# A change to a kernel

A Trainium2 kernel in raw Bass. Each change is traced through the code before it is run; then its result is given, and at the end why.

## The inputs

From the reference program:

~~~python
kernel_name = 'mk_macaron_d1_jaxref_r8_0da64a'
_drawn_inputs = setup_inputs
def setup_inputs(seed: int=0):
    np.random.seed(seed)
    _w = jnp.asarray
    def _L0_attn_setup():
        import jax, jax.numpy as jnp
        import numpy as np
        BATCH, SEQ, D_EMBED, N_HEADS, D_HEAD = (1, 256, 128, 16, 64)
        MASK_VAL = 10000000000.0
        key = jax.random.key(seed)
        ks = jax.random.split(key, 5)
        s = 1.0 / np.sqrt(D_EMBED).astype(np.float32)
        return {'x': jax.random.normal(ks[0], (BATCH, SEQ, D_EMBED), jnp.float32), 'W_Q': jax.random.normal(ks[1], (N_HEADS, D_HEAD, D_EMBED), jnp.float32) * s, 'W_K': jax.random.normal(ks[2], (N_HEADS, D_HEAD, D_EMBED), jnp.float32) * s, 'W_V': jax.random.normal(ks[3], (N_HEADS, D_HEAD, D_EMBED), jnp.float32) * s, 'W_O': jax.random.normal(ks[4], (N_HEADS, D_EMBED, D_HEAD), jnp.float32) * s}
    _L0_attn_in = _L0_attn_setup()
    def _L0_ffn_setup():
        import jax, jax.numpy as jnp
        import numpy as np
        NEG_INF = jnp.float32(-1000000000.0)
        def _router(x, Wr, br, top_k=2):
            logits = jnp.einsum('bsd,de->bse', x, Wr) + br
            _, top_idx = jax.lax.top_k(logits, top_k)
            num_experts = logits.shape[-1]
            mask = jnp.any(top_idx[..., None] == jnp.arange(num_experts), axis=-2)
            sparse_logits = jnp.where(mask, logits, NEG_INF)
            weights = jax.nn.softmax(sparse_logits, axis=-1)
            return (weights, top_idx, mask)
        key = jax.random.key(seed)
        ks = jax.random.split(key, 8)
        B, S, D, E, H = (4, 256, 128, 8, 512)
        sd = 1.0 / np.sqrt(D)
        sh = 1.0 / np.sqrt(H)
        x = jax.random.normal(ks[0], (B, S, D), dtype=jnp.float32)
        Wr = jax.random.normal(ks[1], (D, E), dtype=jnp.float32) * sd
        br = jnp.zeros((E,), dtype=jnp.float32)
        W1 = jax.random.normal(ks[2], (E, D, H), dtype=jnp.float32) * sd
        b1 = jnp.zeros((E, H), dtype=jnp.float32)
        W2 = jax.random.normal(ks[3], (E, H, D), dtype=jnp.float32) * sh
        b2 = jnp.zeros((E, D), dtype=jnp.float32)
        return {'x': x, 'Wr': Wr, 'br': br, 'W1': W1, 'b1': b1, 'W2': W2, 'b2': b2}
    _L0_ffn_in = _L0_ffn_setup()
    _d = {'L0_attn_x': _L0_attn_in['x'], 'L0_attn_W_Q': _L0_attn_in['W_Q'], 'L0_attn_W_K': _L0_attn_in['W_K'], 'L0_attn_W_V': _L0_attn_in['W_V'], 'L0_attn_W_O': _L0_attn_in['W_O'], 'L0_ffn_Wr': _L0_ffn_in['Wr'], 'L0_ffn_br': _L0_ffn_in['br'], 'L0_ffn_W1': _L0_ffn_in['W1'], 'L0_ffn_b1': _L0_ffn_in['b1'], 'L0_ffn_W2': _L0_ffn_in['W2'], 'L0_ffn_b2': _L0_ffn_in['b2']}
    _x0 = _d['L0_attn_x']
    _d['L0_attn_x'] = jax.random.normal(jax.random.fold_in(jax.random.key(seed), 1), (8, 512, 128), dtype=_x0.dtype)
    del _x0
    return _d
def setup_inputs(seed=0):
    import zlib
    import numpy as np
    out = dict(_drawn_inputs(seed))
    spreads = {'L0_ffn_br': (0.0, 0.1), 'L0_ffn_b1': (0.0, 0.1), 'L0_ffn_b2': (0.0, 0.1)}
    factors = {}
    for name, (base, spread) in spreads.items():
        noise = np.random.default_rng([zlib.crc32(name.encode()), seed]).standard_normal(out[name].shape)
        drawn = base * np.exp(spread * noise) if base else spread * noise
        out[name] = jnp.asarray(drawn.astype(out[name].dtype))
    for name, factor in factors.items():
        out[name] = (out[name] * factor).astype(out[name].dtype)
    return out
~~~

## The kernel

This version passes the check below. Parts that the changes do not touch are left out, as marked.

~~~python
import concourse.bass as bass
from concourse import mybir
from contextlib import ExitStack
def macaron_block_kernel(
    nc: bass.Bass,
    x: bass.AP,
    w_q: bass.AP,
    w_k: bass.AP,
    w_v: bass.AP,
    w_o: bass.AP,
    w_r: bass.AP,
    b_r: bass.AP,
    w_1: bass.AP,
    b_1: bass.AP,
    w_2: bass.AP,
    b_2: bass.AP,
    out: bass.AP,
):
    fp32 = mybir.dt.float32
    fp32r = mybir.dt.float32r
    bf16 = mybir.dt.bfloat16
    i32 = mybir.dt.int32
    ALU = mybir.AluOpType
    ACT = mybir.ActivationFunctionType
    AX = mybir.AxisListType
    P = 128
    BATCH, SEQ, D = x.shape
    HEADS, DH, _ = w_q.shape
    TOKENS = BATCH * SEQ
    TILES = TOKENS // P
    QT = SEQ // P
    PAIRS = HEADS // 2
    STEPS = BATCH * PAIRS
    EXPERTS, _, HIDDEN = w_1.shape
    CHUNKS = HIDDEN // P
    TOP = 2
    SCALE = float(DH) ** -0.5
    EPS = 1e-5
    MASKED = -1e10
    R = 2
    TS = R * P
    ROW = D + 16
    TOK, BEST, GATE1, STEP = range(D, D + 4)
    NT = (TOP * TOKENS + EXPERTS * (TS - 1)) // TS
    def full_tiles(batches):
        return -(-(TOP * batches * SEQ - EXPERTS * (TS - 1)) // TS)
    UNITS = [(0, range(0, 3)), (0, range(3, BATCH)), *((1, range(b, b + 1)) for b in range(BATCH))]
    U1 = 2
    TABLES = [[(0, full_tiles(3), range(0, 3)), (full_tiles(3), full_tiles(5), range(3, 5)), (full_tiles(5), NT, range(5, BATCH))],
              [(0, full_tiles(6), range(0, 6)), (full_tiles(6), NT, range(6, BATCH))]]
    TURNS = [(TABLES[0][1][0], TABLES[0][2][0]), ()]
    FIRST_DONE = TABLES[0][2][0] + 2 * EXPERTS
    assert SEQ == 2 * TS and FIRST_DONE < NT
    XRING, WRING, YRING = 3, 3, 16
    BEHIND = 5
    assert NT % XRING == 0
    ctx = ExitStack()
    with ctx:
        def sb(name, shape, dt=fp32):
            return ctx.enter_context(nc.sbuf_tensor(name, shape, dt))
        def sem(name):
            return ctx.enter_context(nc.semaphore(name))
        ident = sb("ident", [P, P])
        causal = sb("causal", [P, SEQ])
        before_bf = sb("before_bf", [P, P], bf16)
        ones_bf = sb("ones_bf", [P, P], bf16)
        ones = sb("ones", [P, P])
        wq_hi, wk_hi, wv_hi = (sb(f"w{n}_hi", [D, PAIRS * P], fp32r) for n in "qkv")
        wq_lo, wk_lo, wv_lo = (sb(f"w{n}_lo", [D, PAIRS * P], fp32r) for n in "qkv")
        wo_t = sb("wo_t", [P, PAIRS * D])
        w2_sb = sb("w2_sb", [P, EXPERTS * CHUNKS * D])
# ... lines 72 to 80 left out
            def __init__(self, name, columns):
                self.columns, self.used = columns, 0
                self.t = sb(name, [P, columns])
            def __call__(self, columns):
                self.used += columns
                assert self.used <= self.columns
                return self.t[:, self.used - columns:self.used]
# ... lines 88 to 95 left out
        P_COL = [0, P, 3 * P, 6 * P]
        PT_COL = [0, 4 * P, 7 * P, 9 * P]
# ... lines 98 to 115 left out
        inv_dram = nc.dram_tensor("inv_dram", [2, 2, P, QT], fp32).ap()
# ... lines 117 to 125 left out
        WIDE = max(len(batches) for _, batches in UNITS) * QT
# ... lines 127 to 133 left out
        REGION = TOKENS + TS
        SPARE = EXPERTS * REGION
# ... lines 136 to 174 left out
        x_slots = [nc.dram_tensor(f"x_slots{f}", [SPARE + TS, ROW], fp32).ap() for f in range(2)]
        y_tiles = nc.dram_tensor("y_tiles", [NT * TS, D], fp32).ap()
        y_rows = nc.dram_tensor("y_rows", [TOP * TOKENS + NT * TS, D], fp32).ap()
        out_rows = out.rearrange("b s d -> (b s) d")
        x_rows = x.rearrange("b s d -> (b s) d")
        psum = ctx.enter_context(nc.psum_tensor("psum", [P, 8, 512], fp32))
        bank = [psum[:, i, :] for i in range(8)]
        X_PARTS = [slice(0, QT), slice(QT, 3 * QT), slice(3 * QT, TILES)]
# ... lines 183 to 188 left out
        wt_ps, wt_hi_ready, wt_lo_ready = sem("wt_ps"), sem("wt_hi_ready"), sem("wt_lo_ready")
        bias_ps, bias_ready = sem("bias_ps"), sem("bias_ready")
        chain = sem("chain")
        norm_ready = sem("norm_ready")
        xr_ready = sem("xr_ready")
        xrt_ps = sem("xrt_ps")
        xt_taken = sem("xt_taken")
        logits_ps = sem("logits_ps")
        logits_taken = sem("logits_taken")
        delta_ready = sem("delta_ready")
        exp_delta = sem("exp_delta")
        counts_ready = sem("counts_ready")
        places_ps = sem("places_ps")
        places_taken = sem("places_taken")
        routed = sem("routed")
        x_put = [[sem(f"x_put{f}_{b}") for b in range(BATCH)] for f in range(2)]
        there_ready = sem("there_ready")
        order_ps = sem("order_ps")
        hits_ready = sem("hits_ready")
        facts_ps = sem("facts_ps")
        tabled = sem("tabled")
        blanked = [sem(f"blanked{f}") for f in range(2)]
        xg_loaded = [sem(f"xg_loaded{i}") for i in range(XRING)]
        w1_loaded = [sem(f"w1_loaded{i}") for i in range(WRING)]
        xgt_ps = sem("xgt_ps")
        xg_hi_ready = sem("xg_hi_ready")
        xg_lo_ready = sem("xg_lo_ready")
        row_taken = sem("row_taken")
        w1_hi_ready = sem("w1_hi_ready")
        w1_lo_ready = sem("w1_lo_ready")
        up_ps = sem("up_ps")
# ... lines 220 to 253 left out
        o_added = sem("o_added")
        def wait(engine, semaphore, value):
            if value > 0:
                engine.wait_ge(semaphore, value)
        S_USES, PT_USES, PT_ACT, PT_DVE, V_PAIRS = 3, 6, 4, 2, 4
        def number_of(engine, table, n, most_it_can_be):
            _, values = nc.values_load_multi_w_load_instructions(
                table[0:1, n:n + 1], engines=[engine], min_val=0, max_val=most_it_can_be,
                skip_runtime_bounds_check_because="the table holds rows of x_slots, and experts clamped to the last")
            return values[0]
        def expert(engine, f, n):
            return number_of(engine, e_i[f], n, EXPERTS - 1)
        def starts_table(f, n):
            return n in [n0 for n0, _, _ in TABLES[f]]
        def table_of(f, n):
            return [n0 <= n < n1 for n0, n1, _ in TABLES[f]].index(True)
        def tables(f, t):
            return f * len(TABLES[0]) + t + 1
        def stored(n):
            return 16 * (n // YRING + 1)
        def last_in_place(j, tiles):
            return [n for n in range(tiles) if n % YRING == j][-1]
        def batch_rows(rows, b):
            return rows[b * SEQ:(b + 1) * SEQ, :].rearrange("(t p) d -> p t d", p=P)
        def unit_tiles(u):
            batches = UNITS[u][1]
            return slice(batches[0] * QT, (batches[-1] + 1) * QT)
        def rows_of(u):
            f, batches = UNITS[u]
            return xr1[batches[0] % 2] if f else xr0[:, unit_tiles(u), :]
        SCATTERED = 16 * TOP * QT
        def pair_cols(i):
            return slice(i % PAIRS * P, (i % PAIRS + 1) * P)
        LONG, SHORT = psum[:, 0:2, :], psum[:, 2:4, :]
        RING_A, RING_B, RING_C, O_BANK = bank[4:8]
        Q_BANK, K_BANK = bank[2:4]
        XT_BANK, AUX = bank[2], bank[3]
        WT_BANKS = [bank[0], bank[1], bank[2]]
        H_BANKS = [(bank[0], bank[1]), (bank[4], bank[5])]
        Y_BANKS = [bank[6], bank[7]]
        def score_tile(t):
            both = (LONG, LONG, SHORT, LONG)[t]
            col = P if t == 1 else 0
            return both[:, :, col:col + (t + 1) * P]
        def route_step(b):
            return 5 if b + 1 < BATCH else 4
        def counted(i):
            b, s = divmod(i, PAIRS)
            if s == 0 and b >= 2:
                return b - 2
            return BATCH - 2 if i == STEPS - 1 else None
        def weights_beside(g):
            return range(2 * (g - 3), 2 * (g - 2)) if 3 <= g < 7 else ()
        TURN_STEP, PUT_STEP, JOIN_STEP, TABLE_STEP = 4, 4, 5, 5
        def prob_tile(i, h, t):
            return probs[i % 2][h][:, P_COL[t]:P_COL[t] + (t + 1) * P]
        block = ctx.enter_context(nc.Block())
        @block.sync
        def _(sp):
            def blank_rows(f, row):
                rows = x_slots[f][bass.ds(row, TS), :].rearrange("(p r) d -> p (r d)", r=R)
                return sp.dma_start(rows, blank[:, :])
            x_tiles = x_rows.rearrange("(t p) d -> p t d", p=P)
            for i, part in enumerate(X_PARTS):
                sp.dma_start(xs[:, part, :], x_tiles[:, part, :]).then_inc(x_loaded[i], 16)
            sp.dma_start(wq_nat, w_q.rearrange("(j a) h e -> (a h) j e", a=2)).then_inc(w_loaded, 16)
            sp.dma_start(wk_nat, w_k.rearrange("(j a) h e -> (a h) j e", a=2)).then_inc(w_loaded, 16)
            sp.dma_start(wv_nat, w_v.rearrange("(j a) h e -> (a h) j e", a=2)).then_inc(w_loaded, 16)
            sp.dma_start(wo_nat, w_o.rearrange("a e h -> e a h")).then_inc(w_loaded, 16)
            sp.dma_start(b2_bc[:, :, :], b_2.rearrange("(o e) d -> o e d", o=1).broadcast_to([P, EXPERTS, D])).then_inc(w2_loaded, 16)
            sp.dma_start(w2_sb[:, :].rearrange("p (e d) -> p e d", d=D), w_2.rearrange("e (c p) d -> p (e c) d", p=P)).then_inc(w2_loaded, 16)
            sp.wait_ge(zeros_ready, 1)
            for f in range(2):
                blank_rows(f, SPARE).then_inc(blanked[f], 16)
            def blank_ends(f):
                _, values = nc.values_load_multi_w_load_instructions(
                    end_i[f][0:1, 0:EXPERTS], engines=[mybir.EngineType.SP], min_val=0, max_val=SPARE - TS,
                    skip_runtime_bounds_check_because="an expert's rows end a tile before its region's end at the latest")
                for row in values:
                    blank_rows(f, row).then_inc(blanked[f], 16)
                sp.wait_ge(blanked[f], 16 * (EXPERTS + 1))
            def load_tile(f, n):
                c = f * NT + n
                if starts_table(f, n):
                    sp.wait_ge(tabled, tables(f, table_of(f, n)))
                row = number_of(mybir.EngineType.SP, row_i[f], n, SPARE)
                e = expert(mybir.EngineType.SP, f, n)
                wait(sp, w1_lo_ready, c - WRING + 1)
                sp.dma_start(w1_raw[n % WRING][:, :], w_1[bass.ds(e, 1), :, :].rearrange("o d n -> (o d) n")).then_inc(w1_loaded[n % WRING], 16)
                if starts_table(f, n):
                    t = table_of(f, n)
                    if t == len(TABLES[f]) - 1:
                        blank_ends(f)
                    for b in TABLES[f][t][2]:
                        sp.wait_ge(x_put[f][b], SCATTERED)
                wait(sp, row_taken, c - XRING + 1)
                sp.dma_start(xg[n % XRING][:, :], x_slots[f][bass.ds(row, TS), :].rearrange("(p r) d -> p (r d)", r=R)).then_inc(xg_loaded[n % XRING], 16)
            def store_tile(n):
                sp.wait_ge(y_ready, n + 1)
                sp.dma_start(y_tiles[n * TS:(n + 1) * TS, :].rearrange("(p r) d -> p r d", r=R), y_sb[n % YRING][:, :, :]).then_inc(y_stored[n % YRING], 16)
            def spread_sums(i):
                par = i % 2
                sp.wait_ge(inv_ready, i + 1)
                sp.dma_start(inv_dram[par].rearrange("h q t -> q h t"), inv_sum[par][:, :, :]).then_inc(inv_stored, 16)
                sp.wait_ge(inv_stored, 16 * (i + 1))
                for h in range(2):
                    sp.dma_start(
                        inv_bc[par][h * DH:(h + 1) * DH, :, :],
                        inv_dram[par, h].rearrange("q (o t) -> o q t", o=1).broadcast_to([DH, P, QT]),
                    ).then_inc(inv_loaded[par], 16)
# ... lines 364 to 376 left out
            for j in range(YRING):
                sp.wait_ge(y_put[j], R * stored(last_in_place(j, NT)))
            for b in range(BATCH):
                for k in range(TOP):
                    sp.dma_start(ye[b][k], batch_rows(y_rows, k * BATCH + b)).then_inc(ye_loaded[b], 16)
            for b in range(BATCH):
                sp.wait_ge(combined, b + 1)
                sp.dma_start(batch_rows(out_rows, b), xs[:, b * QT:(b + 1) * QT, :]).then_inc(out_stored, 16)
            sp.wait_ge(out_stored, 16 * BATCH)
        @block.gpsimd
        def _(pool):
# ... lines 388 to 409 left out
                          allow_small_or_imprecise_dtypes=True)
            pool.iota(slot_no[:, :], pattern=[[1, R]], base=0, channel_multiplier=R,
                      allow_small_or_imprecise_dtypes=True)
            pool.iota(number[:, :], pattern=[[0, 1]], base=0, channel_multiplier=1)
            pool.iota(own_row[:, :], pattern=[[1, EXPERTS]], base=0, channel_multiplier=0,
                      allow_small_or_imprecise_dtypes=True)
            pool.iota(tile_no[:, :], pattern=[[1, NT]], base=0, channel_multiplier=0,
                      allow_small_or_imprecise_dtypes=True)
            pool.iota(behind[:, :, :], pattern=[[TS, NT], [1, R]], base=TOKENS, channel_multiplier=R,
                      allow_small_or_imprecise_dtypes=True).then_inc(const_ready, 1)
            pool.wait_ge(const_ready, 2)
            pool.tensor_scalar(behind[:, :, :], behind[:, :, :], 1.0 / TOKENS, None, ALU.mult)
            pool.tensor_scalar(slot_no[:, :], slot_no[:, :], 0.5, None, ALU.add)
            pool.affine_select(out=causal[:, SEQ - P:SEQ], in_=causal[:, SEQ - P:SEQ], compare_op=ALU.is_ge, fill=MASKED, base=0,
                               pattern=[[-1, P]], channel_multiplier=1).then_inc(const_ready, 1)
            def put(u, k, t):
                f = UNITS[u][0]
                at_tile = unit_tiles(u).start + t
                pool.indirect_dma_start(
                    out=x_slots[f][:, :], out_offset=bass.IndirectOffsetOnAxis(ap=slot[f][:, k, at_tile:at_tile + 1], axis=0),
                    in_=rows_of(u)[:, t, :], in_offset=None).then_inc(x_put[f][at_tile // QT], 16)
            def join(b):
                pool.wait_ge(ya_loaded[b % 2], SCATTERED * (b // 2 + 1))
                batch = xs[:, b * QT:(b + 1) * QT, :]
                pool.tensor_tensor(batch, batch, xa[b % 2], ALU.add).then_inc(first_added, 1)
                pool.wait_ge(first_added, b)
                pool.tensor_tensor(batch, batch, xc[b % 2], ALU.add).then_inc(joined, 1)
            def all_stored(tiles):
                for j in range(YRING):
                    pool.wait_ge(y_stored[j], stored(last_in_place(j, tiles)))
            def fetch(b, t, k, tiles):
                pool.indirect_dma_start(
                    out=(xa, xc)[k][b % 2][:, t, :], out_offset=None, in_=y_tiles[0:tiles * TS, :],
                    in_offset=bass.IndirectOffsetOnAxis(ap=y_at[:, k, b * QT + t:b * QT + t + 1], axis=0),
                ).then_inc(ya_loaded[b % 2], 16)
            def put_results(n):
                pool.wait_ge(y_ready, NT + n + 1)
                for r in range(R):
                    pool.indirect_dma_start(
                        out=y_rows[:, :], out_offset=bass.IndirectOffsetOnAxis(ap=y_tok[n % YRING][:, r:r + 1], axis=0),
                        in_=y_sb[n % YRING][:, r, :], in_offset=None).then_inc(y_put[n % YRING], 16)
            for u in range(U1):
                pool.wait_ge(routed, u + 1)
                for t in range(unit_tiles(u).stop - unit_tiles(u).start):
                    for k in range(TOP):
                        put(u, k, t)
            for b, tiles in ((0, FIRST_DONE), (1, NT)):
                all_stored(tiles)
                pool.wait_ge(found, b + 1)
                for t in range(QT):
                    for k in range(TOP):
                        fetch(b, t, k, tiles)
            for i in range(STEPS):
                b, s = divmod(i, PAIRS)
                pool.wait_ge(s_ps, S_USES * i + 1)
                if i == 0:
                    join(1)
                if s < QT and b + 2 < BATCH:
                    if s == 0:
                        pool.wait_ge(xat_ps, b + 1)
                        wait(pool, joined, b + 1)
                        pool.wait_ge(found, b + 3)
                    for k in range(TOP):
                        fetch(b + 2, s, k, NT)
                if s == JOIN_STEP and b + 2 < BATCH:
                    join(b + 2)
                first = PUT_STEP if b + 2 < BATCH else 1
                if b >= 2 and first <= s < first + QT:
                    pool.wait_ge(routed, U1 + b - 1)
                    for k in range(TOP):
                        put(U1 + b - 2, k, s - first)
            pool.wait_ge(routed, U1 + 7)
            for t in range(QT):
                for k in range(TOP):
                    put(U1 + 6, k, t)
            for n in range(NT):
                put_results(n)
                if n == 8:
                    pool.wait_ge(routed, U1 + 8)
                    for t in range(QT):
                        for k in range(TOP):
                            put(U1 + 7, k, t)
        @block.scalar
        def _(act):
            act.dma_start(wr_sb[:, :], w_r).then_inc(router_w_loaded, 16)
            act.dma_start(br_bc[:, :], b_r.rearrange("(o e) -> o e", o=1).broadcast_to([P, EXPERTS])).then_inc(router_w_loaded, 16)
            act.dma_start(b1_nat, b_1.rearrange("e (c p) -> (e c) p", p=P)).then_inc(router_w_loaded, 16)
            def normalise(g):
                for t in range(g * QT, (g + 1) * QT):
                    ins = act.activation(xr0[:, t, 0:D], xs[:, t, :], ACT.Identity, bias=shift[:, t:t + 1], scale=rstd[:, t:t + 1])
                ins.then_inc(xr_ready, 1)
            def take_rows(g, source):
                act.wait_ge(xrt_ps, g + 1)
                wait(act, logits_ps, g - 1)
                act.activation(xt[g % 2][:, :], source, ACT.Copy).then_inc(xt_taken, 1)
            def take_gates(u):
                act.wait_ge(delta_ready, u + 1)
                width = unit_tiles(u).stop - unit_tiles(u).start
                act.activation(e_delta[:, 0:width], delta[:, 0:width], ACT.Exp).then_inc(exp_delta, 1)
            def take_weights(n):
                act.wait_ge(wt_ps, n + 1)
                cols = slice(n % 2 * 512, (n % 2 + 1) * 512)
                dst = (wq_hi, wk_hi, wv_hi, wo_t)[n // 2]
                act.activation(dst[:, cols], WT_BANKS[n % 3], ACT.Copy, scale=SCALE if n < 2 else 1.0).then_inc(wt_hi_ready, 1)
            def prepare_bias():
                act.wait_ge(bias_ps, 1)
                act.activation(b1_t[:, :], bank[5][:, 0:EXPERTS * CHUNKS], ACT.Copy).then_inc(bias_ready, 1)
            def take_for_attention(b, source):
                act.wait_ge(xat_ps, b + 1)
                act.activation(xn_hi[b % 2][:, :], source, ACT.Copy).then_inc(xn_hi_ready, 1)
            def experts(f):
                def high_w(n):
                    c = f * NT + n
                    act.wait_ge(w1_loaded[n % WRING], 16 * (c // WRING + 1))
                    wait(act, up_ps, 2 * (c - 1))
                    act.activation(w1_hi[n % 2][:, :], w1_raw[n % WRING][:, :], ACT.Copy).then_inc(w1_hi_ready, 1)
                def high_x(n):
                    c = f * NT + n
                    act.wait_ge(xgt_ps, c + 1)
                    wait(act, up_ps, 2 * (c - 1))
                    act.activation(xg_hi[n % 2][:, :], XT_BANK[:, 0:TS], ACT.Copy).then_inc(xg_hi_ready, 1)
                def relu(n):
# ... lines 532 to 534 left out
                    e = expert(mybir.EngineType.Activation, f, n)
                    wait(act, y_ps, c - 1)
                    for k in range(CHUNKS):
                        if k % 2 == 0:
# ... lines 539 to 560 left out
            def take_q(i):
                act.wait_ge(qk_ps, 2 * i + 1)
                wait(act, s_ps, S_USES * (i - 1))
                act.activation(q_hi[i % 2][:, :], Q_BANK, ACT.Copy).then_inc(q_hi_ready, 1)
            def take_k(i):
                act.wait_ge(qk_ps, 2 * i + 2)
                act.activation(k_hi[i % 2][:, :], K_BANK, ACT.Copy).then_inc(k_hi_ready, 1)
            def take_v(c, ring):
                act.wait_ge(v_ps, c + 1)
                wait(act, z_ps, V_PAIRS * (c // QT - 1))
                act.activation(v_sb[c // QT % 2][:, c % QT, :], ring, ACT.Copy).then_inc(v_ready, 1)
            def exps(i, use, tiles):
                act.wait_ge(max_ready, S_USES * i + use + 1)
                for t in tiles:
                    for h in range(2):
                        ins = act.activation(prob_tile(i, h, t), prob_tile(i, h, t), ACT.Exp, scale=-1.0,
                                             bias=neg_max[i % 2][:, h, t:t + 1], accum_out=row_sum[i % 2][:, h, t:t + 1])
                ins.then_inc(exp_done, 1)
            def transposed(i, h):
                act.wait_ge(pt_ps, PT_USES * i + 3 * h + 1)
                wait(act, z_ps, i)
                act.activation(probs_t[h][:, 0:4 * P], RING_A, ACT.Copy).then_inc(pt_act, 1)
                act.wait_ge(pt_ps, PT_USES * i + 3 * h + 3)
                act.activation(probs_t[h][:, 8 * P:10 * P], RING_C[:, 0:2 * P], ACT.Copy).then_inc(pt_act, 1)
# ... lines 585 to 628 left out
        def _(dve):
            chained = [0]
            def mark(ins):
                chained[0] += 1
                ins.then_inc(chain, 1)
                return chained[0]
            def link(ins):
                dve.wait_ge(chain, mark(ins))
            def go_on(work, steps=1):
                for n, _ in enumerate(work):
                    if n + 1 == steps:
                        return
            def finish(work):
                for _ in work:
                    pass
            def chain_of(first, then):
                yield from first
                yield from then
            def measure(tokens, col):
                for n in range(tokens.shape[1]):
                    ins = dve.bn_stats(bn[:, col + n, :], tokens[:, n, :])
                    if n + 1 == tokens.shape[1]:
                        link(ins)
                    yield
# ... lines 653 to 681 left out
            def normalise(tokens, dst, col, ready):
                for n in range(tokens.shape[1]):
                    ins = dve.tensor_scalar(dst[:, n, 0:D], tokens[:, n, :], mean[:, col + n:col + n + 1],
                                            rstd[:, col + n:col + n + 1], ALU.subtract, ALU.mult)
                    if n % QT == QT - 1:
                        ins.then_inc(ready, 1)
                    yield
            def width(u):
                return unit_tiles(u).stop - unit_tiles(u).start
            def wide(per_token, u):
                return per_token.rearrange("p (t o) -> p t o", o=1).broadcast_to([P, width(u), EXPERTS])
            def per_expert(row, u):
                return row.rearrange("p (o e) -> p o e", o=1).broadcast_to([P, width(u), EXPERTS])
            def take_logits(u, source):
                w = width(u)
                dve.wait_ge(logits_ps, (UNITS[u][1][-1] + 1) + BATCH * UNITS[u][0])
                dve.tensor_tensor(logit[:, 0:w, :], source[:, 0:w * EXPERTS].rearrange("p (t e) -> p t e", e=EXPERTS),
                                  per_expert(br_bc[:, :], u), ALU.add).then_inc(logits_taken, 1)
# ... lines 700 to 703 left out
                def hottest(values, largest, best, hot_k):
                    link(dve.tensor_reduce(largest, values, AX.X, ALU.max))
                    yield
                    link(dve.tensor_tensor(eq[:, 0:w, :], values, wide(largest, u), ALU.is_equal))
                    yield
                    link(dve.tensor_tensor(eq[:, 0:w, :], eq[:, 0:w, :], per_expert(rank[:, :], u), ALU.mult))
                    yield
                    link(dve.tensor_reduce(best, eq[:, 0:w, :], AX.X, ALU.max))
                    yield
                    link(dve.tensor_tensor(hot_k, per_expert(rank[:, :], u), wide(best, u), ALU.is_equal))
                    yield
# ... lines 715 to 725 left out
            def place_rows(u, source):
# ... lines 727 to 753 left out
                yield
                dve.tensor_copy(slot[f][:, :, unit_tiles(u)], at_row[:, :, 0:w]).then_inc(routed, 1)
                yield
            def seek_tiles(f, t, ahead):
# ... lines 758 to 790 left out
            def write_table(f, t, source):
# ... lines 792 to 805 left out
                yield
                dve.tensor_scalar(e_i[f][:, cols], e_i[f][:, cols], float(EXPERTS - 1), None, ALU.min).then_inc(tabled, 1)
                yield
            def find_results(b):
                tiles = slice(b * QT, (b + 1) * QT)
                each = [P, TOP, QT, NT]
                def of_tiles(row):
                    return row.rearrange("p (o n) -> p o n", o=1).broadcast_to([P, TOP * QT, NT])
# ... lines 814 to 828 left out
            def find_all():
                for b in range(BATCH):
                    yield from find_results(b)
            def split_weights(n):
                cols = slice(n % 2 * 512, (n % 2 + 1) * 512)
                hi, lo = ((wq_hi, wq_lo), (wk_hi, wk_lo), (wv_hi, wv_lo))[n // 2]
                dve.wait_ge(wt_hi_ready, n + 1)
                dve.scalar_tensor_tensor(out=lo[:, cols], in0=WT_BANKS[n % 3], scalar=SCALE if n < 2 else 1.0,
                                         in1=hi[:, cols].bitcast(fp32), op0=ALU.mult, op1=ALU.subtract,
                                         ).then_inc(wt_lo_ready, 1)
            def experts(f):
                b2_done = {}
                def low_w(n):
                    c = f * NT + n
                    dve.wait_ge(w1_hi_ready, c + 1)
                    dve.tensor_tensor(w1_lo[n % 2][:, :], w1_raw[n % WRING][:, :], w1_hi[n % 2][:, :].bitcast(fp32),
                                      ALU.subtract).then_inc(w1_lo_ready, 1)
                def low_x(n):
                    c = f * NT + n
                    dve.wait_ge(xg_hi_ready, c + 1)
                    dve.tensor_tensor(xg_lo[n % 2][:, :], XT_BANK[:, 0:TS], xg_hi[n % 2][:, :].bitcast(fp32),
                                      ALU.subtract).then_inc(xg_lo_ready, 1)
# ... lines 851 to 881 left out
                def take_y(n):
                    c = f * NT + n
                    dve.wait_ge(y_ps, c + 1)
                    dve.wait_ge(chain, b2_done[n])
                    for r in range(R):
                        ins = dve.scalar_tensor_tensor(out=y_sb[n % YRING][:, r, :], in0=Y_BANKS[n % 2][:, r * D:(r + 1) * D],
                                                       scalar=gate[n % 4][:, r:r + 1], in1=b2g[n % 4][:, r, :],
                                                       op0=ALU.mult, op1=ALU.add)
                    ins.then_inc(y_ready, 1)
# ... lines 891 to 942 left out
            def split_for_attention(b):
                dve.wait_ge(xn_hi_ready, b + 1)
                dve.tensor_tensor(xn_lo[b % 2][:, :], RING_A, xn_hi[b % 2][:, :].bitcast(fp32),
                                  ALU.subtract).then_inc(xn_lo_ready, 1)
            def split_q(i):
                dve.wait_ge(q_hi_ready, i + 1)
                dve.tensor_tensor(q_lo[i % 2][:, :], Q_BANK, q_hi[i % 2][:, :].bitcast(fp32), ALU.subtract).then_inc(qk_lo_ready, 1)
            def split_k(i):
                dve.wait_ge(k_hi_ready, i + 1)
                dve.tensor_tensor(k_lo[i % 2][:, :], K_BANK, k_hi[i % 2][:, :].bitcast(fp32), ALU.subtract).then_inc(qk_lo_ready, 1)
            def maxima(i, use, tiles):
                dve.wait_ge(s_ps, S_USES * i + use + 1)
                wait(dve, exp_done, S_USES * (i - 1))
                wait(dve, pt_ps, PT_USES * (i - 1))
                for t in tiles:
                    for h in range(2):
                        ins = dve.tensor_tensor_reduce(out=prob_tile(i, h, t), in0=score_tile(t)[:, h, :], in1=causal[:, SEQ - (t + 1) * P:SEQ],
                                                       scale=-1.0, scalar=-2.0 * MASKED, op0=ALU.add, op1=ALU.min,
                                                       accum_out=neg_max[i % 2][:, h, t:t + 1])
                ins.then_inc(max_ready, 1)
            def invert(i):
                dve.wait_ge(exp_done, S_USES * (i + 1))
                wait(dve, inv_stored, 16 * (i - 1))
                dve.reciprocal(inv_sum[i % 2][:, :, :], row_sum[i % 2][:, :, :]).then_inc(inv_ready, 1)
            def transposed(i, h):
                dve.wait_ge(pt_ps, PT_USES * i + 3 * h + 2)
                wait(dve, z_ps, i)
                dve.tensor_copy(probs_t[h][:, 4 * P:8 * P], RING_B).then_inc(pt_dve, 1)
            def divide_by_sums(i):
                dve.wait_ge(z_ps, i + 1)
                dve.wait_ge(inv_loaded[i % 2], 32 * (i // 2 + 1))
                wait(dve, o_ps, i)
                dve.tensor_tensor(z_sb.rearrange("p (t q) -> p t q", t=QT), RING_C.rearrange("p (t q) -> p t q", t=QT),
                                  inv_bc[i % 2].rearrange("p q t -> p t q"), ALU.mult).then_inc(z_ready, 1)
            def batch_of(b):
                return xs[:, b * QT:(b + 1) * QT, :]
            def add_out(b):
                dve.wait_ge(o_ps, PAIRS * (b + 1))
                dve.tensor_tensor(batch_of(b), O_BANK.rearrange("p (t d) -> p t d", t=QT), batch_of(b), ALU.add).then_inc(o_added, 1)
                dve.wait_ge(o_added, b + 1)
            def second_rows(b, col):
                if b >= 2:
                    dve.wait_ge(x_put[1][b - 2], SCATTERED)
                yield from normalise(batch_of(b), xr1[b % 2], col, xr_ready)
            def last_unit():
                b = BATCH - 1
                yield from measure(batch_of(b), 0)
                yield from moments(slice(0, QT))
                yield from second_rows(b, 0)
            def next_measures(b):
                if b + 1 < BATCH:
                    dve.wait_ge(joined, b + 2)
                    yield from measure(batch_of(b + 1), 0)
            def norms(b):
                if b > 0:
                    yield from measure(batch_of(b - 1), QT)
                yield from moments(slice(0 if b + 1 < BATCH else QT, 2 * QT if b > 0 else QT))
                if b + 1 < BATCH:
                    yield from normalise(batch_of(b + 1), xa[(b + 1) % 2], 0, xa_ready)
                if b > 0:
                    yield from second_rows(b - 1, QT)
            def first_norm():
                dve.wait_ge(ya_loaded[0], SCATTERED)
                link(dve.tensor_tensor(batch_of(0), batch_of(0), xa[0], ALU.add))
                yield
                dve.tensor_tensor(batch_of(0), batch_of(0), xc[0], ALU.add).then_inc(joined, 1)
                dve.wait_ge(joined, 1)
                yield
                yield from measure(batch_of(0), 0)
                yield from moments(slice(0, QT))
                yield from normalise(batch_of(0), xa[0], 0, xa_ready)
# ... lines 1014 to 1068 left out
            def unit_moments(u):
                cols = unit_tiles(u)
                yield from moments(cols)
                dve.scalar_tensor_tensor(out=shift[:, cols], in0=mean[:, cols], scalar=-1.0, in1=rstd[:, cols],
                                         op0=ALU.mult, op1=ALU.mult).then_inc(norm_ready, 1)
                yield
            def part_measures(i):
                dve.wait_ge(x_loaded[i], 16)
                yield from measure(xs[:, X_PARTS[i], :], X_PARTS[i].start)
            def name_tiles():
                dve.tensor_scalar(its_expert[:, 0:1], number[:, :], EXPERTS - 1, None, ALU.bitwise_and)
                link(dve.tensor_scalar(its_expert[:, 1:2], number[:, :], 3, None, ALU.logical_shift_right))
                link(dve.tensor_copy(place_f[:, :], its_expert[:, :]))
                dve.tensor_scalar(own[:, :], own_row[:, :], place_f[:, 0:1], None, ALU.is_equal)
                dve.tensor_scalar(facts[:, 1:2], place_f[:, 0:1], -1.0, float(EXPERTS), ALU.mult, ALU.add)
                dve.tensor_scalar(begins[:, :], place_f[:, 0:1], float(REGION), None, ALU.mult)
                link(dve.tensor_scalar(place_f[:, 1:2], place_f[:, 1:2], float(TS), None, ALU.mult))
                link(dve.tensor_tensor(begins[:, :], begins[:, :], place_f[:, 1:2], ALU.add))
                link(dve.tensor_scalar(facts[:, 0:1], begins[:, :], -float(SPARE), None, ALU.add))
# ... lines 1088 to 1123 left out
        def _(pe):
            def transpose_rows(g, rows, dst):
                pe.wait_ge(xr_ready, g + 1)
                for t in range(QT):
                    ins = pe.transpose(dst[:, t * P:(t + 1) * P], rows[:, t, 0:D], ident[:, :])
                ins.then_inc(xrt_ps, 1)
            def logits(g, dst, col):
                pe.wait_ge(xt_taken, g + 1)
                for t in range(QT):
                    to = col + t * EXPERTS
                    ins = pe.matmul(dst[:, to:to + EXPERTS], xt[g % 2][:, t * P:(t + 1) * P], wr_sb[:, :], start=True, stop=True)
                ins.then_inc(logits_ps, 1)
# ... lines 1136 to 1152 left out
            def order_tiles(f, t, dst):
                pe.wait_ge(there_ready, tables(f, t))
                pe.matmul(dst[:, 0:1], before_bf[:, :], there_bf[:, :], start=True, stop=True).then_inc(order_ps, 1)
            def list_tiles(f, t, dst):
                pe.wait_ge(hits_ready, tables(f, t))
                pe.matmul(dst[:, 8:8 + 3 * NT], ones[:, :], hits[:, :, :].rearrange("p i n -> p (i n)"), start=True, stop=True).then_inc(facts_ps, 1)
            def prepare_bias():
                rows = EXPERTS * CHUNKS
                pe.transpose(bank[5][:, 0:rows], b1_nat, ident[0:rows, 0:rows]).then_inc(bias_ps, 1)
            def prepare_weights(n):
                pe.wait_ge(w_loaded, 64)
                wait(pe, wt_hi_ready, n - 2)
                wait(pe, wt_lo_ready, min(n - 2, 6))
                for a in range(4):
                    j = 4 * (n % 2) + a
                    rows = (wq_nat, wk_nat, wv_nat)[n // 2][:, j, :] if n < 6 else wo_nat[:, 2 * j:2 * j + 2, :].rearrange("e a h -> e (a h)")
                    ins = pe.transpose(WT_BANKS[n % 3][:, a * P:(a + 1) * P], rows, ident[:, :])
                ins.then_inc(wt_ps, 1)
            def split_matmul(dst, hi, lo, moving_hi, moving_lo):
                pe.matmul(dst, lo, moving_hi, start=True, stop=False)
                pe.matmul(dst, hi, moving_lo, start=False, stop=False)
                return pe.matmul(dst, hi, moving_hi, start=False, stop=True)
            def experts(f):
                def transpose_x(n):
                    c = f * NT + n
                    pe.wait_ge(xg_loaded[n % XRING], 16 * (c // XRING + 1))
                    wait(pe, xg_lo_ready, c)
                    for r in range(R):
                        ins = pe.transpose(XT_BANK[:, r * P:(r + 1) * P], xg[n % XRING][:, r * ROW:r * ROW + D], ident[:, :])
                    ins.then_inc(xgt_ps, 1)
                def up(n):
                    c = f * NT + n
                    pe.wait_ge(xg_lo_ready, c + 1)
                    pe.wait_ge(w1_lo_ready, c + 1)
                    wait(pe, h_ready, 2 * (c - 1))
                    for k in range(CHUNKS):
                        cols = slice(k * P, (k + 1) * P)
                        ins = split_matmul(H_BANKS[n % 2][k // 2][:, k % 2 * TS:(k % 2 + 1) * TS],
                                           w1_hi[n % 2][:, cols], w1_lo[n % 2][:, cols], xg_hi[n % 2][:, :], xg_lo[n % 2][:, :])
                        if k % 2 == 1:
                            ins.then_inc(up_ps, 1)
                def down(n, e):
                    c = f * NT + n
                    pe.wait_ge(h_ready, 2 * (c + 1))
                    wait(pe, y_ready, c - 1)
                    for r in range(R):
                        for k in range(CHUNKS):
                            ins = pe.matmul(Y_BANKS[n % 2][:, r * D:(r + 1) * D], h_t[n % 2][:, k, r * P:(r + 1) * P],
                                            w2_sb[:, bass.ds(e * (CHUNKS * D) + k * D, D)],
                                            start=(k == 0), stop=(k == CHUNKS - 1))
                    ins.then_inc(y_ps, 1)
                e = {}
                def know(n):
                    if starts_table(f, n):
                        pe.wait_ge(tabled, tables(f, table_of(f, n)))
                    e[n] = expert(mybir.EngineType.PE, f, n)
                transpose_x(0)
                know(0)
                for n in range(NT):
# ... lines 1212 to 1225 left out
                    if f == 1 and n == 7:
                        pe.wait_ge(logits_taken, U1 + 8)
                        count(U1 + 7, AUX)
                    if f == 1 and n == 10:
# ... lines 1230 to 1233 left out
            def project_qk(i):
                b = i // PAIRS
                pair = pair_cols(i)
                if i % PAIRS == 0:
                    pe.wait_ge(xn_lo_ready, b + 1)
                split_matmul(Q_BANK, wq_hi[:, pair], wq_lo[:, pair], xn_hi[b % 2][:, :], xn_lo[b % 2][:, :]).then_inc(qk_ps, 1)
                split_matmul(K_BANK, wk_hi[:, pair], wk_lo[:, pair], xn_hi[b % 2][:, :], xn_lo[b % 2][:, :]).then_inc(qk_ps, 1)
            def project_v(c, ring):
                first = c // V_PAIRS * V_PAIRS
                b = first // PAIRS
                if c % PAIRS == 0:
                    pe.wait_ge(xn_lo_ready, b + 1)
                rows = slice(c % QT * P, (c % QT + 1) * P)
                cols = slice(pair_cols(first).start, pair_cols(first).start + V_PAIRS * P)
                split_matmul(ring, xn_hi[b % 2][:, rows], xn_lo[b % 2][:, rows], wv_hi[:, cols], wv_lo[:, cols]).then_inc(v_ps, 1)
            def scores(i, t):
                tile = slice(t * P, (t + 1) * P)
                for n, (k, q) in enumerate(((k_lo, q_hi), (k_hi, q_lo), (k_hi, q_hi))):
                    k, q = k[i % 2], q[i % 2]
                    for h in range(2):
                        m = slice(h * DH, (h + 1) * DH)
                        ins = pe.matmul(score_tile(t)[:, h, :], k[m, tile], q[m, 0:(t + 1) * P], start=(n == 0), stop=(n == 2))
                return ins
            def transposes(i, h):
                src = probs[i % 2][h]
                def square(k, t):
                    return src[:, P_COL[t] + k * P:P_COL[t] + (k + 1) * P]
                wait(pe, pt_act, PT_ACT * i + 1 if h else 0)
                for t in range(QT):
                    ins = pe.transpose(RING_A[:, t * P:(t + 1) * P], square(0, t), ident[:, :])
                ins.then_inc(pt_ps, 1)
                wait(pe, pt_dve, PT_DVE * i + 1 if h else 0)
                for n, (k, t) in enumerate(((1, 1), (1, 2), (1, 3), (2, 2))):
                    ins = pe.transpose(RING_B[:, n * P:(n + 1) * P], square(k, t), ident[:, :])
                ins.then_inc(pt_ps, 1)
                wait(pe, pt_act, PT_ACT * i + 2 if h else 0)
                for n, (k, t) in enumerate(((2, 3), (3, 3))):
                    ins = pe.transpose(RING_C[:, n * P:(n + 1) * P], square(k, t), ident[:, :])
                ins.then_inc(pt_ps, 1)
            def attend(i):
                pe.wait_ge(v_ready, QT * (i // V_PAIRS + 1))
                pe.wait_ge(pt_act, PT_ACT * (i + 1))
                pe.wait_ge(pt_dve, PT_DVE * (i + 1))
                for k in range(QT):
                    for h in range(2):
                        m = slice(h * DH, (h + 1) * DH)
                        col = i % V_PAIRS * P + h * DH
                        ins = pe.matmul(RING_C[m, k * P:SEQ], v_sb[i // V_PAIRS % 2][:, k, col:col + DH],
                                        probs_t[h][:, PT_COL[k]:PT_COL[k] + SEQ - k * P], start=(k == 0), stop=(k == QT - 1))
                ins.then_inc(z_ps, 1)
            def project_out(i):
                pe.wait_ge(z_ready, i + 1)
                wait(pe, o_added, i // PAIRS)
                for t in range(QT):
                    ins = pe.matmul(O_BANK[:, t * D:(t + 1) * D], z_sb[:, t * P:(t + 1) * P], wo_t[:, pair_cols(i)],
                                    start=(i % PAIRS == 0 and t == 0), stop=(i % PAIRS == PAIRS - 1), skip_group_check=True)
                ins.then_inc(o_ps, 1)
            def attention():
                def turn_for_attention(b):
                    pe.wait_ge(xa_ready, b + 1)
                    for t in range(QT):
                        ins = pe.transpose(RING_A[:, t * P:(t + 1) * P], xa[b % 2][:, t, :], ident[:, :])
                    ins.then_inc(xat_ps, 1)
                def ring_a_taken(i):
# ... lines 1298 to 1302 left out
                    if b > 0 and s == route_step(b) + 1:
                        pe.wait_ge(logits_taken, U1 + b)
                    if counted(i) is not None:
                        pe.wait_ge(places_taken, U1 + counted(i) + 1)
                    if b == BATCH - 1 and s == TABLE_STEP:
                        pe.wait_ge(hits_ready, tables(1, 0))
# ... lines 1309 to 1318 left out
                for i in range(STEPS):
                    b, s = divmod(i, PAIRS)
                    wait(pe, max_ready, S_USES * i)
                    pe.wait_ge(qk_lo_ready, 2 * (i + 1))
                    scores(i, 3).then_inc(s_ps, 1)
                    scores(i, 2).then_inc(s_ps, 1)
                    if i > 0:
                        pe.wait_ge(v_ready, min(i + QT - 1, STEPS))
                        ring_a_taken(i - 1)
                        pe.wait_ge(exp_done, S_USES * i)
                        wait(pe, z_ready, i - 1)
                        transposes(i - 1, 0)
                    if i > 1:
# ... lines 1332 to 1337 left out
                    if i + QT - 1 < STEPS:
                        wait(pe, pt_dve, PT_DVE * i)
                        project_v(i + QT - 1, RING_B)
                    if i > 0:
# ... lines 1342 to 1368 left out
            for u in range(U1):
                batches = UNITS[u][1]
                wait(pe, logits_taken, u)
                for n, g in enumerate(batches):
                    wait(pe, xt_taken, g - 1)
                    transpose_rows(g, xr0[:, g * QT:(g + 1) * QT, :], bank[6 + g % 2])
                    for half in weights_beside(g):
# ... lines 1376 to 1380 left out
                for t in range(1 if u == 0 else 0):
                    order_tiles(0, t, bank[3])
                    list_tiles(0, t, bank[3])
            pe.wait_ge(logits_taken, U1)
            prepare_bias()
            for t in (1, 2):
# ... lines 1387 to 1389 left out
            pe.wait_ge(wt_lo_ready, 6)
            pe.wait_ge(places_taken, U1)
            pe.wait_ge(bias_ready, 1)
            pe.wait_ge(w2_loaded, 32)
# ... lines 1394 to 1399 left out
_INS = ["L0_attn_x", "L0_attn_W_Q", "L0_attn_W_K", "L0_attn_W_V", "L0_attn_W_O", "L0_ffn_Wr", "L0_ffn_br",
        "L0_ffn_W1", "L0_ffn_b1", "L0_ffn_W2", "L0_ffn_b2"]
_OUTS = [((8, 512, 128), "float32")]
def kernel(**inputs):
# ... lines 1404 to 1409 left out
    for name in _INS:
        a = _np.ascontiguousarray(inputs[name])
        arrays[f"in_{name}_dram"] = a
        args.append(nc.dram_tensor(f"in_{name}_dram", a.shape, _mybir.dt.from_np(a.dtype), kind="ExternalInput").ap())
    for i, (shape, dtype) in enumerate(_OUTS):
        dt = _mybir.dt.from_np(_np.dtype(dtype))
        args.append(nc.dram_tensor(f"out_{i}_dram", shape, dt, kind="ExternalOutput").ap())
# ... lines 1417 to 1420 left out
~~~

## The check

Each version is built for the chip and then run in the instruction-level simulator with its race detector on. The run must end, and the outputs must be finite and agree with the reference within bounds. A version can fail by a data race, a semaphore race, a deadlock, NaN or inf, wrong values, a read of memory that it has not written, or a refusal by the build. The simulator fills memory that was never written with NaN and refuses most reads of bytes that still belong to an earlier tile.

## Change 1, to the kernel above

~~~diff
--- before.py
+++ after.py
@@ -53,6 +53,7 @@
     assert SEQ == 2 * TS and FIRST_DONE < NT
     XRING, WRING, YRING = 3, 3, 16
     BEHIND = 5
+    UNDERWAY = 3
     assert NT % XRING == 0
     ctx = ExitStack()
     with ctx:
@@ -201,7 +202,8 @@
         places_ps = sem("places_ps")
         places_taken = sem("places_taken")
         routed = sem("routed")
-        x_put = [[sem(f"x_put{f}_{b}") for b in range(BATCH)] for f in range(2)]
+        x_lane = [sem(f"x_lane{i}") for i in range(UNDERWAY)]
+        x_put = [sem(f"x_put{b}") for b in range(BATCH)]
         there_ready = sem("there_ready")
         order_ps = sem("order_ps")
         hits_ready = sem("hits_ready")
@@ -344,8 +346,13 @@
                     t = table_of(f, n)
                     if t == len(TABLES[f]) - 1:
                         blank_ends(f)
-                    for b in TABLES[f][t][2]:
-                        sp.wait_ge(x_put[f][b], SCATTERED)
+                    if f == 0:
+                        puts = TOP * QT * TABLES[f][t][2].stop
+                        for j in range(UNDERWAY):
+                            sp.wait_ge(x_lane[j], 16 * len(range(j, puts, UNDERWAY)))
+                    else:
+                        for b in TABLES[f][t][2]:
+                            sp.wait_ge(x_put[b], SCATTERED)
                 wait(sp, row_taken, c - XRING + 1)
                 sp.dma_start(xg[n % XRING][:, :], x_slots[f][bass.ds(row, TS), :].rearrange("(p r) d -> p (r d)", r=R)).then_inc(xg_loaded[n % XRING], 16)
             def store_tile(n):
@@ -422,12 +429,12 @@
             pool.tensor_scalar(slot_no[:, :], slot_no[:, :], 0.5, None, ALU.add)
             pool.affine_select(out=causal[:, SEQ - P:SEQ], in_=causal[:, SEQ - P:SEQ], compare_op=ALU.is_ge, fill=MASKED, base=0,
                                pattern=[[-1, P]], channel_multiplier=1).then_inc(const_ready, 1)
-            def put(u, k, t):
+            def put(u, k, t, done):
                 f = UNITS[u][0]
                 at_tile = unit_tiles(u).start + t
                 pool.indirect_dma_start(
                     out=x_slots[f][:, :], out_offset=bass.IndirectOffsetOnAxis(ap=slot[f][:, k, at_tile:at_tile + 1], axis=0),
-                    in_=rows_of(u)[:, t, :], in_offset=None).then_inc(x_put[f][at_tile // QT], 16)
+                    in_=rows_of(u)[:, t, :], in_offset=None).then_inc(done, 16)
             def join(b):
                 pool.wait_ge(ya_loaded[b % 2], SCATTERED * (b // 2 + 1))
                 batch = xs[:, b * QT:(b + 1) * QT, :]
@@ -452,7 +459,9 @@
                 pool.wait_ge(routed, u + 1)
                 for t in range(unit_tiles(u).stop - unit_tiles(u).start):
                     for k in range(TOP):
-                        put(u, k, t)
+                        number_put = TOP * (unit_tiles(u).start + t) + k
+                        wait(pool, x_lane[number_put % UNDERWAY], 16 * (number_put // UNDERWAY))
+                        put(u, k, t, x_lane[number_put % UNDERWAY])
             for b, tiles in ((0, FIRST_DONE), (1, NT)):
                 all_stored(tiles)
                 pool.wait_ge(found, b + 1)
@@ -477,18 +486,18 @@
                 if b >= 2 and first <= s < first + QT:
                     pool.wait_ge(routed, U1 + b - 1)
                     for k in range(TOP):
-                        put(U1 + b - 2, k, s - first)
+                        put(U1 + b - 2, k, s - first, x_put[b - 2])
             pool.wait_ge(routed, U1 + 7)
             for t in range(QT):
                 for k in range(TOP):
-                    put(U1 + 6, k, t)
+                    put(U1 + 6, k, t, x_put[6])
             for n in range(NT):
                 put_results(n)
                 if n == 8:
                     pool.wait_ge(routed, U1 + 8)
                     for t in range(QT):
                         for k in range(TOP):
-                            put(U1 + 7, k, t)
+                            put(U1 + 7, k, t, x_put[7])
         @block.scalar
         def _(act):
             act.dma_start(wr_sb[:, :], w_r).then_inc(router_w_loaded, 16)
@@ -982,7 +991,7 @@
                 dve.wait_ge(o_added, b + 1)
             def second_rows(b, col):
                 if b >= 2:
-                    dve.wait_ge(x_put[1][b - 2], SCATTERED)
+                    dve.wait_ge(x_put[b - 2], SCATTERED)
                 yield from normalise(batch_of(b), xr1[b % 2], col, xr_ready)
             def last_unit():
                 b = BATCH - 1
~~~

### Trace

1. The diff, hunk by hunk.
 - `UNDERWAY = 3`, a Python constant.
 - Semaphores: `x_put` falls from a 2 x 8 grid to a list of 8; three `x_lane` semaphores appear.
 - SP `load_tile`: for `f == 0` the wait on each batch's `x_put[0][b]` becomes three lane waits; for `f == 1` it reads `x_put[b]`.
 - Pool `put`: a new parameter `done` names the semaphore incremented by 16.
 - Pool first-layer loop: a lane wait precedes each put, which increments that lane.
 - Three pool call sites for the second layer pass `x_put[b - 2]`, `x_put[6]`, `x_put[7]`.
 - DVE `second_rows`: `x_put[1][b - 2]` becomes `x_put[b - 2]`.
 No buffer, bank, shape or operand of an instruction changes.

2. Names and counts. `UNDERWAY` is set in the kernel body before the `sem` calls, so every closure sees it. Semaphores fall from 16 to 11. `number_put` shadows neither `number` (a tile) nor `number_of`. `wait(engine, semaphore, value)` is defined above the blocks and emits nothing for value 0.

3. Numbering of puts. `number_put = TOP * (unit_tiles(u).start + t) + k`, with QT = 4 and TOP = 2. Unit 0 holds batches 0 to 2, tiles 0 to 11, so numbers 0 to 23. Unit 1 starts at tile 12 and ends at 31, so numbers 24 to 63. The order is contiguous with no gap or repeat, and `U1 = 2` covers both units.

4. Pool's lane waits, by hand. Puts 0, 1, 2 have value 0 and go out unguarded, one on each lane. Put 3 waits lane 0 >= 16, which put 0 alone provides. Put 24 waits lane 0 >= 128; the earlier lane 0 puts are 0, 3, ..., 21, which is 8, giving exactly 128. Put 63 waits lane 0 >= 16 * 21 = 336; earlier puts 0 to 60 number 21. Put 62 on lane 2 waits 16 * 20 = 320, and puts 2 to 59 number 20. Each lane therefore has at most one put in flight.

5. Can increments of two puts mix in a lane and meet a wait early? The Trainium skill's DMA page warns that engines finish separately, so two DMAs in flight on one semaphore can fill a count before the first has landed. Here the second is issued on a lane only after the full count of the first, so 128 on lane 0 means that puts 0 to 21 of that lane have all landed. The sharing is closed by `wait(pool, x_lane[number_put % UNDERWAY], 16 * (number_put // UNDERWAY))`.

6. SP's values. `puts = TOP * QT * TABLES[f][t][2].stop`.
 - Table 0: stop 3, 24 puts; `len(range(j, 24, 3))` is 8 for each lane: 128 each.
 - Table 1: stop 5, 40 puts; lanes have 14, 13, 13: 224, 208, 208.
 - Table 2: stop 8, 64 puts; 22, 21, 21: 352, 336, 336.
 The totals match the increments issued, 64 in all. The waits cover every put from number 0, which is no less than the old per-batch waits, since batches are numbered in order.

7. Is SP's wait at 128 on lane 0 ambiguous because put 24 raises it to 144? Put 24's increments come only after pool itself has seen 128, so the 128th count belongs to put 21 on every schedule. At 224 the same holds: lane 0's 14th put is number 39, and number 42 waits for it. No wait can be met by different increments, and nothing clears a lane.

8. Does the data that SP reads have all its writers ordered? Table 0's loads read `x_slots[0]` after batches 0 to 2 have landed by the three lane values. Later puts, of batches 3 to 7, may still be writing while table 0 loads run, as the old per-batch waits also allowed; which rows each tile reads comes from `row_i`, written in left-out lines and unaltered. The blank writes still precede these waits through `blank_ends`, at the last table only. The set of completed scatters before any load is the same or larger.

9. The sources. A first-layer put reads `rows_of(u)[:, t, :]` and slot column `at_tile`, both guarded by `routed >= u + 1`, which still precedes the loop. No printed line waited on `x_put[0]` other than SP's, so no other reader of the row loses its ordering. Whether a left-out line names `x_put[...][...]` cannot be read; the diff lists no such line.

10. Second layer. `put(U1 + b - 2, ...)` belongs to `UNITS[U1 + b - 2]`, which is batch b - 2, so the old index `at_tile // QT` was b - 2. For U1 + 6 it was 6 and for U1 + 7 it was 7. Each batch receives 4 * 2 = 8 puts, 128 = `SCATTERED`. Batches 0 to 5 come from steps with b = 2 to 7: for b = 7, `first = 1`, steps 1 to 4, still four tiles. `f == 1` tables wait over `range(0, 6)` and `range(6, 8)`: all eight semaphores, each with its own increments. Since the first layer no longer touches `x_put`, no count from it leaks in.

11. DVE `second_rows(b)` overwrites `xr1[b % 2]` once `x_put[b - 2]` is 128, that is, once the scatter that reads that buffer has finished. Old and new name the same eight increments.

12. Could pool's new waits close a cycle? Pool now sits in the first-layer loop until scatters finish, instead of only queueing them. What a scatter needs is its own descriptors and data; each waited put was issued earlier on pool. No put depends on SP, DVE or PE after `routed`. `routed` for unit 1 comes from DVE, PE and ACT; the pool actions printed that it might need, the constants, lie before the loop. SP table 0 needs puts 0 to 23, of which the last three, 21 to 23, need only 18 to 20. After the loop `all_stored(FIRST_DONE)` waits for SP's stores, and SP by then can have all lanes. Puts 61, 62, 63 are issued without anyone waiting for them on pool, which SP's table 2 wait closes. The chain runs one way.

13. Weighing. The riskiest new access is SP's load from `x_slots[0]` after cumulative lane counts instead of per-batch ones; it holds because pool's wait keeps one put per lane in flight and `len(range(j, puts, UNDERWAY))` counts exactly that lane's puts. Legality is unchanged and no operand is new. The remaining doubt is the left-out lines and the builder. The forecast is a pass, with pool merely issuing the first scatters more slowly.

Verdict before the run: it passes the check (chance of passing: 92 in 100).

### Result

The version passed the check. It also gave the right result on a Trainium2 chip.

## Why change 1 passed

A near version failed with a semaphore race:

~~~text
SemaphoreRace: Pool (I-2093) waits for semaphore $126 x_put0_0 >= 16, which can be met by Pool (I-2084) (incremented it to 16) and also by Pool (I-2090) (incremented it to 48): on hardware the wait may pass after either.
~~~

From that version to this one (the hunks that bear on the fault; 3 others are left out):

~~~diff
--- before.py
+++ after.py
@@ -203,5 +203,6 @@
         places_taken = sem("places_taken")
         routed = sem("routed")
-        x_put = [[sem(f"x_put{f}_{b}") for b in range(BATCH)] for f in range(2)]
+        x_lane = [sem(f"x_lane{i}") for i in range(UNDERWAY)]
+        x_put = [sem(f"x_put{b}") for b in range(BATCH)]
         there_ready = sem("there_ready")
         order_ps = sem("order_ps")
@@ -346,6 +347,11 @@
                     if t == len(TABLES[f]) - 1:
                         blank_ends(f)
-                    for b in TABLES[f][t][2]:
-                        sp.wait_ge(x_put[f][b], SCATTERED)
+                    if f == 0:
+                        puts = TOP * QT * TABLES[f][t][2].stop
+                        for j in range(UNDERWAY):
+                            sp.wait_ge(x_lane[j], 16 * len(range(j, puts, UNDERWAY)))
+                    else:
+                        for b in TABLES[f][t][2]:
+                            sp.wait_ge(x_put[b], SCATTERED)
                 wait(sp, row_taken, c - XRING + 1)
                 sp.dma_start(xg[n % XRING][:, :], x_slots[f][bass.ds(row, TS), :].rearrange("(p r) d -> p (r d)", r=R)).then_inc(xg_loaded[n % XRING], 16)
@@ -424,10 +430,10 @@
             pool.affine_select(out=causal[:, SEQ - P:SEQ], in_=causal[:, SEQ - P:SEQ], compare_op=ALU.is_ge, fill=MASKED, base=0,
                                pattern=[[-1, P]], channel_multiplier=1).then_inc(const_ready, 1)
-            def put(u, k, t):
+            def put(u, k, t, done):
                 f = UNITS[u][0]
                 at_tile = unit_tiles(u).start + t
                 pool.indirect_dma_start(
                     out=x_slots[f][:, :], out_offset=bass.IndirectOffsetOnAxis(ap=slot[f][:, k, at_tile:at_tile + 1], axis=0),
-                    in_=rows_of(u)[:, t, :], in_offset=None).then_inc(x_put[f][at_tile // QT], 16)
+                    in_=rows_of(u)[:, t, :], in_offset=None).then_inc(done, 16)
             def join(b):
                 pool.wait_ge(ya_loaded[b % 2], SCATTERED * (b // 2 + 1))
@@ -454,8 +460,7 @@
                 for t in range(unit_tiles(u).stop - unit_tiles(u).start):
                     for k in range(TOP):
-                        earlier = TOP * (unit_tiles(u).start + t) + k - UNDERWAY
-                        if earlier >= 0:
-                            pool.wait_ge(x_put[0][earlier // (TOP * QT)], 16 * (earlier % (TOP * QT) + 1))
-                        put(u, k, t)
+                        number_put = TOP * (unit_tiles(u).start + t) + k
+                        wait(pool, x_lane[number_put % UNDERWAY], 16 * (number_put // UNDERWAY))
+                        put(u, k, t, x_lane[number_put % UNDERWAY])
             for b, tiles in ((0, FIRST_DONE), (1, NT)):
                 all_stored(tiles)
~~~

The easiest place to break is a semaphore shared by several scatters in flight. The Trainium skill's DMA page says that a DMA's engines finish independently, so a partial count reached by two DMAs in flight does not show which has landed.

The near version did this. With three puts outstanding on `x_put[0][0]`, put 3 waited for 16, meaning put 0. The message names two increments that can meet that wait, one to 16 and one to 48; 48 is likely the third put's.

Here `number_put % UNDERWAY` gives each of the three outstanding puts its own lane. `wait(pool, x_lane[number_put % UNDERWAY], 16 * (number_put // UNDERWAY))` stands before the next put on that lane, so put 3 waits for lane 0 at 16, and only put 0 has incremented lane 0. Put 24 waits for 128, which the eight puts 0, 3, ..., 21 supply.

SP's partial totals hold for the same reason: before table 1 SP waits for at least 224, 208 and 208 on the lanes, for 14, 13 and 13 puts, and put 42 cannot start on lane 0 until pool has seen 224. The deciding rule, that an increment which a wait does not count must be ordered after the wait or after the increments that it counts, agrees with the message and that page; one put in flight per lane meets it here.

The trace in hindsight. Steps 5 and 7 decided it: pool's full-count wait before each reuse of a lane makes both pool's and SP's thresholds unambiguous. Recounting steps 4 and 6 gives the same values, from 16 for put 3 to 336 for put 63, and 352, 336 and 336 at the end. Step 9 left open whether an unprinted line still used the old two-index `x_put`; the passing build and run settle that for this program. Step 12's one-way chain is also borne out, since the run ended. The result on the chip was right as well.

To carry over. When waits on partial counts are added to a stream of DMAs, check for each wait, a second waiter's included, that every increment which it does not count is ordered after the wait or after the increments that it counts; at the semaphore's last total, as at table 2, no such increment is left.
